# A change to a kernel

A Trainium2 kernel in raw Bass. Each change is traced through the code before it is run; then its result is given, and at the end why.

## The inputs

From the reference program:

~~~python
kernel_name = 'mk_adj_preln_d4_adj_r2_604ab9'
~~~

The reference program's inputs, by name, type and shape:

~~~text
x: float32 [4096, 128]
adj: float32 [4096, 4096]
L0_gnn_W: float32 [128, 128]
L0_gnn_b: float32 [128]
L0_gnn_gamma: float32 [128]
L0_gnn_beta: float32 [128]
L1_gnn_W: float32 [128, 128]
L1_gnn_b: float32 [128]
L2_gnn_W: float32 [128, 128]
L2_gnn_B: float32 [128]
L2_gnn_mu: float32 [1]
L2_gnn_sigma: float32 [1]
L3_gnn_weight: float32 [128, 128]
L3_gnn_bias: float32 [128]
~~~

## The kernel

This version passes the check below. Parts that the changes do not touch are left out, as marked.

~~~python
import concourse.bass as bass
from concourse import mybir
from contextlib import ExitStack
P = 128
N = 4096
PANEL = 512
NP = N // PANEL
B = PANEL // P
NBLK = N // P
TILE_SLOTS = 9
S_SLOTS = 3
KEEP_AT, USE_AT = (0, 2, 3, 5), (-8, -6, -5, -4)
ONES_AHEAD = 2
KEPT_LOAD_AHEAD = 9
Y_SLOTS = 2
MAIN_BANKS, CHAIN_BANKS, SMALL_BANKS = 3, 2, 3
ROW_SUMS_BANK = ("main", 1)
IN, L0, L1A, L1B, L2, L3 = "input", 0, 1, 2, 3, 4
LN_EPS = 1e-5
BN_EPS = 1e-5
DEG_EPS = 1e-6
TINY = 1e-18
CUTOFF = 0.5
LAST_ROW_AFTER = (L0, 0, 4)
HALVED_VISITS = (NP - 1, 2 * NP - 1, 3 * NP - 1)
X_PAIR_BEHIND_VISIT = {NP - 1: 1, 2 * NP - 1: 2, 4 * NP - 1: 3}
FIRST_ROW = ("norm 0 norm 1", "scale 0 transpose 0", "scale 1 support 0", "transpose 1 support 1", "", "", "", "")
INPUT_ORDERS = {0: ("norm",), 4: ("scale", "transpose"), 5: ("support",)}
LN_SLOTS = 8
KEPT = ("x..x..x.",
# ... lines 31 to 34 left out
        "xx...xxx",
        "x..xx..x",
        "x..x...x")
HOLD = 7
def kept_in_dram(i, j):
    return KEPT[i][j] == "x"
def early_layer0(i, j):
    return j == i + 1 and i < 3
STAGES = {
    IN: [(0, "norm"), (0, "scale"), (0, "transpose"), (0, "support")],
    "batch_norm": [(0, "bn_apply"), (2, "untranspose"), (2, "norm"), (3, "scale")],
    L1A: [(2, "dense")],
    L1B: [(1, "dense"), (2, "norm"), (4, "transpose"), (6, "support")],
# ... lines 48 to 50 left out
MAKES = {("batch_norm", "scale"): (L1A, 2), (L1A, "dense"): (L1B, 2),
         (L1B, "support"): (L2, 2), (L2, "norm"): (L3, 1)}
def sweeps():
    up = range(NP)
    fresh_last = lambda i, rest: [*range(i - 1), *rest, *range(max(i - 1, 0), i)]
    rows = [(i, j, False, j <= i or early_layer0(i, j)) for i in up
            for j in ([0] if i == 1 else []) + fresh_last(i, range(NP - 1, i, -1))[:7 if i != 1 else 6] + [i]]
    l0 = [(i, j, True, False) for i in up for j in range(i + 1, NP) if not early_layer0(i, j)]
    l1a = [(i, j, True, False) for j in up for i in (0, 1)] + [(1, 0, False, True)]
    l1a += [(i, j, True, j < i) for i in range(2, NP) for j in fresh_last(i, range(i, NP))]
    turn = [(1, 1), (2, 2), (0, 0), (1, 0), (2, 1), (2, 0)]
    turn += [(i, j) for i in range(3, NP) for j in fresh_last(i, [i])]
    l1b = [(NP - 1 - i, NP - 1 - j, True, j < i) for i, j in turn]
    l2 = [(i, j, True, j < i) for i, j in turn]
    l3 = [(i, j, True, False) for i in up for j in range(i, NP)]
    return [(None, L0, rows), (L0, None, l0), (L1A, L1B, l1a), (L1B, L2, l1b), (L2, L3, l2), (L3, None, l3)]
class Step:
    def __init__(self, kind, layer=None, i=0, j=0, visit=None, k=None, e=None, bank=None, bank_uses=0, bank_free=None,
                 first=False, last=False, operand=None, products=0, ready=None, stages=None,
                 norm=None, ev=None, ev_free=0, rows=None, rows_free=0, ht=None, ht_free=0, ht_e=None,
                 support=None, chain_count=0, main_count=0, n=None):
        self.kind, self.layer = kind, layer
        self.i, self.j, self.visit = i, j, visit
        self.k = k
        self.e, self.bank, self.bank_uses = e, bank, bank_uses
        self.bank_free = bank_free
        self.first, self.last = first, last
        self.operand, self.ready = operand, ready
        self.products, self.stages = products, stages
        self.norm = norm
        self.ev, self.ev_free = ev, ev_free
        self.rows, self.rows_free = rows, rows_free
        self.ht, self.ht_free, self.ht_e = ht, ht_free, ht_e
        self.support = support
        self.chain_count, self.main_count = chain_count, main_count
        self.n = n
class Planner:
    def __init__(self):
        self.steps, self.visits = [], []
        self.tick = 0
        self.count = dict.fromkeys(["product", "main", "chain", "small", "norm", "first_norms", "result", "biased"], 0)
        self.readers = {"ev": [], "rows": [], "ht": []}
        self.open = []
        self.late = []
        self.made_by, self.due, self.made = {}, {}, {}
        self.silu_norms = []
        self.row_adds, self.row_visit = 0, None
        self.groups, self.bank_user = {}, {}
        self.size = {}
    def emit(self, kind, **fields):
        self.steps.append(Step(kind, **fields))
        return self.steps[-1]
    def small(self, kind, **fields):
        e = self.count["small"]
        self.count["small"] += 1
        return self.emit(kind, e=e, bank=e % SMALL_BANKS, bank_uses=e // SMALL_BANKS, **fields)
    def take(self, buffer):
        readers = self.readers[buffer]
        readers.append(None)
        n = len(readers) - 1
        return {buffer: n, buffer + "_free": readers[n - 2] + 1 if n >= 2 else 0}
    def stage(self, panel):
        _, what = panel.stages.pop(0)
        layer, i = panel.layer, panel.i
# ... lines 115 to 125 left out
                s.silu_free = self.silu_norms[s.silu - 2] + 1 if s.silu >= 2 else 0
                self.silu_norms.append(None)
            if layer == L3:
                s.result, s.bias3 = self.count["result"], self.made["bias3"]
                self.count["result"] += 1
        elif what == "untranspose":
            panel.e = self.small("untranspose", layer=layer, i=i, ev=panel.ev, ready=panel.ready).e
            self.readers["ev"][panel.ev] = panel.e
        elif what == "bn_apply":
            ev = self.take("ev")
            panel.ev, panel.ready = ev["ev"], ("bn_applied", i + 1)
            self.emit("bn_apply", i=i, **ev)
        elif what == "norm":
            s = self.emit("norm", layer=layer, i=i, norm=self.count["norm"], rows=None, e=None)
            self.count["norm"] += 1
            if layer == L1B:
                half = self.take("rows")
                panel.rows, s.rows, s.rows_free = half["rows"], half["rows"], half["rows_free"]
            if layer in ("batch_norm", L2):
                s.e = panel.e
            if layer == L1B:
                s.silu, s.biased = panel.silu, panel.biased
                self.silu_norms[s.silu] = s.norm
            panel.norm = s.norm
            made_by = ("norm", s.norm)
        elif what == "scale":
            s = self.emit("scale", layer=layer, i=i, norm=panel.norm)
# ... lines 153 to 168 left out
        if (layer, what) in MAKES:
# ... lines 170 to 172 left out
    def begin(self, layer, i, start, **fields):
        panel = Step("panel", layer=layer, i=i, stages=[(start + d, w) for d, w in STAGES[layer]], **fields)
        self.open.append(panel)
        return panel
# ... lines 177 to 179 left out
        def run(orders):
            words = orders.split()
            while words:
                what, i = words.pop(0), int(words.pop(0))
                if what == "product":
                    j = int(words.pop(0))
                    self.product(visit_of[i, j], L0, i, j, "chain")
                else:
                    assert inputs[i].stages[0][1] == what, (what, i)
                    self.stage(inputs[i])
# ... lines 190 to 218 left out
    def run_due(self):
        for panel in self.open:
            while panel.stages and panel.stages[0][0] <= self.tick:
                self.stage(panel)
        self.open = [p for p in self.open if p.stages]
        ready = [t for t in self.late if self.due.get((t[1], t[3]), 1 << 30) <= self.tick]
        kept = [t for t in self.late if t[0] <= len(self.visits) - (HOLD)]
        if kept or ready:
            for t in ready + [t for t in kept if t not in ready]:
                self.late.remove(t)
                self.product(*t, "chain")
            self.run_due()
    def take_until(self, made, what):
        while what not in made:
            self.stage(next(panel for panel in self.open if panel.stages))
    def need(self, layer, j):
        self.take_until(self.made_by, (layer, j))
    def product(self, v, layer, i, j, kind):
        self.need(layer, j)
        key = (kind, layer, i)
        if key not in self.groups:
            taken = [g.bank for g in self.groups.values()]
            free = [(kind, b) for b in range(MAIN_BANKS if kind == "main" else CHAIN_BANKS)]
            if kind == "chain" and layer == L0:
                free += [("main", MAIN_BANKS - 1)]
            free = [b for b in free if b not in taken]
            bank = min(free, key=lambda b: (b[0] != kind, self.bank_user.get(b, (kind, 0))[1]))
            self.groups[key] = Step("group", bank=bank, products=0, bank_free=self.bank_user.get(bank, (kind, 0)))
        g = self.groups[key]
        g.products += 1
        last = g.products == self.size[key]
        k = self.count["product"]
        self.emit("product", k=k, visit=v, layer=layer, i=i, j=j, bank=g.bank, first=g.products == 1,
                  last=last, bank_free=g.bank_free, operand=self.made_by[layer, j])
        self.count["product"] += 1
        self.tick += 1
        if not last:
            return
        del self.groups[key]
        n = self.count[kind]
        self.count[kind] += 1
        self.bank_user[g.bank] = (kind, n + 1)
        if kind == "chain":
            self.emit("chain_evacuate", layer=layer, i=i, bank=g.bank, k=k, main_count=self.count["main"])
            self.made["partial", layer, i] = n + 1
            if (layer, i) == (L0, NP - 1):
                self.emit("degree_rows_load")
                self.emit("layer0_evacuate", i=i, chain_count=n + 1)
        elif layer == L0:
            self.emit("layer0_evacuate", i=i, bank=g.bank, k=k, chain_count=self.made["partial", layer, i])
        else:
            ev = self.take("ev")
            self.emit("main_evacuate", layer=layer, i=i, bank=g.bank, k=k,
                      chain_count=self.made.get(("partial", layer, i), 0), **ev)
            self.begin(layer, i, self.tick, ready=("main", n), **ev)
# ... lines 274 to 278 left out
        seeds, masks, freed, before = [], [], [], 0
# ... lines 280 to 282 left out
        def place(k, order, step):
            at.setdefault(k, []).append((order, step))
# ... lines 285 to 335 left out
        first, last = {}, {}
# ... lines 337 to 371 left out
            steps += [Step("load", visit=v) for v in loads.get(t, [])]
        self.steps = steps
    def run(self):
        all_sweeps = sweeps()
        for main, chain, tiles in all_sweeps:
            for i, _, m, ch in tiles:
                for key, on in ((("main", main, i), m), (("chain", chain, i), ch)):
                    self.size[key] = self.size.get(key, 0) + on
        for n, (main, chain, tiles) in enumerate(all_sweeps):
            if main == L1A:
                self.layer0_visits = len(self.visits)
            if chain == L0:
                self.first_sweep(tiles)
# ... lines 385 to 393 left out
            for i, j, m, ch in tiles:
                if (main, i, j) == (L0, 2, NP - 1):
                    self.emit("layer3_degrees")
                v = len(self.visits)
                self.visits.append(Step("visit", i=i, j=j))
                if m:
                    self.product(v, main, i, j, "main")
                if (main, i, j) == LAST_ROW_AFTER:
                    self.small("degree_rows")
                    self.product(self.last_row, L0, NP - 1, NP - 1, "chain")
                if ch:
                    if self.due.get((chain, j), 1 << 30) <= self.tick:
                        self.product(v, chain, i, j, "chain")
# ... lines 407 to 415 left out
def graph_layers_kernel(nc, x_in, adj_in, w0, b0, gamma, beta, w1, b1, w2, b2, mu, sigma, w3, b3, out):
    fp32, bf16 = mybir.dt.float32, mybir.dt.bfloat16
    ACT = mybir.ActivationFunctionType
    ALU = mybir.AluOpType
    steps, visits = Planner().run()
    with ExitStack() as ctx:
        def sb(name, shape):
            return ctx.enter_context(nc.sbuf_tensor(name, shape, fp32))
        def sem(name):
            return ctx.enter_context(nc.semaphore(name))
        kept = nc.dram_tensor("kept_weights", [NP, NP, P, B, PANEL], fp32, kind="Internal").ap()
        degrees = nc.dram_tensor("degrees", [NBLK, P], fp32, kind="Internal").ap()
# ... lines 428 to 432 left out
        partial = sb("partial", [P, NP, PANEL])
        row_acc = recips
        degree_rows = weights[:, 0:2].rearrange("p s b n -> p (s b) n")
        operand_of = {L0: operands[1], L1A: operands[0], L1B: operands[1], L2: operands[0], L3: operands[1]}
        support0 = operands[0]
        sums_t = sb("sums_t", [P, 2, PANEL])
# ... lines 439 to 446 left out
        col_vec = sb("col_vec", [P, 2])
        radial_in = sb("radial_in", [1, 2])
        radial = sb("radial", [P, 5])
        ident = sb("ident", [P, P])
# ... lines 451 to 453 left out
        minus_half = sb("minus_half", [P, NBLK])
# ... lines 455 to 459 left out
        ln_stats = sb("ln_stats", [P, B, 6])
        ln_mv = sb("ln_mv", [P, B, 2])
        ln_var = sb("ln_var", [P, LN_SLOTS, B])
        ln_negmean = sb("ln_negmean", [P, LN_SLOTS, B])
        ln_rstd = sb("ln_rstd", [P, LN_SLOTS, B])
        ln_scale = sb("ln_scale", [P, B])
        ln_shift = sb("ln_shift", [P, LN_SLOTS, B])
        bn_stats = sb("bn_stats", [P, NP, 6])
        bn_mv = sb("bn_mv", [P, 2])
        bn_var = sb("bn_var", [P, 1])
        bn_rstd = sb("bn_rstd", [P, 1])
        bn_affine = sb("bn_affine", [P, 3])
        def psum(name):
            return ctx.enter_context(nc.psum_tensor(name, [P, PANEL], fp32))
        banks = {("main", b): psum(f"main_{b}") for b in range(MAIN_BANKS)}
        banks.update({("chain", b): psum(f"chain_{b}") for b in range(CHAIN_BANKS)})
        small = [psum(f"small_{b}") for b in range(SMALL_BANKS)]
        row_sums = banks[ROW_SUMS_BANK][:, 0:NBLK]
        def by_block(ap):
            return ap.rearrange("p (b n) -> p b n", b=B)
# ... lines 480 to 483 left out
        consts_loaded = sem("consts_loaded")
# ... lines 485 to 489 left out
        products_done = sem("products_done")
        small_done = sem("small_done")
        small_taken = [sem(f"small_taken_{b}") for b in range(SMALL_BANKS)]
        main_taken = sem("main_taken")
        chain_taken = sem("chain_taken")
        rows_added = sem("rows_added")
        folds_done = sem("folds_done")
        sums_read = sem("sums_read")
        blocks_added = sem("blocks_added")
        layer0_out = sem("layer0_out")
        bn_applied = sem("bn_applied")
        normed = sem("normed")
        variance_ready = sem("variance_ready")
        rstd_ready = sem("rstd_ready")
        shift_ready = sem("shift_ready")
        degree_ready = sem("degree_ready")
        operand0_ready = sem("operand0_ready")
        degree_line_ready = sem("degree_line_ready")
        degrees_stored = sem("degrees_stored")
        degree_rows_loaded = sem("degree_rows_loaded")
# ... lines 510 to 513 left out
        bn_affine_ready = sem("bn_affine_ready")
# ... lines 515 to 524 left out
        dve_order = sem("dve_order")
        def on_all(v):
            return v.rearrange("(a n) -> a n", a=1).broadcast_to([P, P])
# ... lines 528 to 533 left out
        CONSTS_LOADED = 16 * len(consts)
        CONSTS_MADE = 4
        def wait_loaded(engine, v):
            engine.wait_ge(tile_loaded[visits[v].slot], 16 * visits[v].turn)
        def tile_of(v):
            slot = visits[v].slot
            return tiles[:, slot, :, :] if slot < TILE_SLOTS else weights[:, S_SLOTS - 1, :, :]
        def wait_taken(engine, e):
            engine.wait_ge(small_taken[e % SMALL_BANKS], e // SMALL_BANKS + 1)
        def wait_slot_free(engine, free):
            if free is None:
                return
            if free[0] == "stored":
                engine.wait_ge(weights_stored[free[1]], 16 * free[2])
            else:
                engine.wait_ge(products_done, free[1])
        def wait_weights(engine, ready):
            if ready[0] == "loaded":
                engine.wait_ge(weights_loaded[ready[1]], 16 * ready[2])
            else:
                engine.wait_ge(weights_masked, ready[1])
                if ready[2]:
                    engine.wait_ge(diagonal_cleared, ready[2])
        block = ctx.enter_context(nc.Block())
        @block.sync
        def _(sp):
            def load_x(pair):
                pair_blocks = slice(2 * B * pair, 2 * B * pair + 2 * B)
                sp.dma_start(x[:, pair_blocks, :], x_in[:, pair_blocks, :]).then_inc(x_loaded[pair], 16)
            load_x(0)
            for s in steps:
                if s.kind == "load":
                    v = visits[s.visit]
                    if v.before is not None:
                        old = visits[v.before]
                        if old.k:
                            sp.wait_ge(products_done, old.k)
                        if old.added:
                            sp.wait_ge(rows_added, old.added)
                        if old.radial:
                            sp.wait_ge(weights_masked, old.radial)
                    if s.visit in HALVED_VISITS:
                        halves = [(slice(0, 2), tile_loaded[v.slot]), (slice(2, 4), second_half_loaded[s.visit])]
                    else:
                        halves = [(slice(0, 4), tile_loaded[v.slot])]
                    for part, loaded in halves:
                        sp.dma_start(tile_of(s.visit)[:, part, :], adj_in[v.i, v.j, :, part, :]).then_inc(loaded, 16)
                    if s.visit in X_PAIR_BEHIND_VISIT:
                        load_x(X_PAIR_BEHIND_VISIT[s.visit])
                elif s.kind == "radial_load":
                    sp.wait_ge(weights_stored[s.stored[0]], 16 * s.stored[1])
                    wait_slot_free(sp, s.free)
                    sp.dma_start(weights[:, s.n % S_SLOTS, :, :], kept[s.i, s.j, :, :, :])\
                        .then_inc(weights_loaded[s.n % S_SLOTS], 16)
        @block.gpsimd
        def _(pool):
            nc.gpsimd.memset(ident[:, :], 0.0).then_inc(zeroed, 1)
            nc.gpsimd.memset(ones[:, :], 1.0).then_inc(consts_made, 1)
            nc.gpsimd.memset(tiny[:, :], TINY).then_inc(consts_made, 1)
            nc.gpsimd.memset(minus_half[:, :], -0.5).then_inc(consts_made, 1)
            pool.wait_ge(zeroed, 1)
            nc.gpsimd.affine_select(out=ident[:, :], in_=ident[:, :], compare_op=ALU.not_equal, fill=1.0, base=0,
                                    pattern=[[-1, P]], channel_multiplier=1).then_inc(consts_made, 1)
            pool.wait_ge(consts_made, CONSTS_MADE)
            pool.wait_ge(first_consts_loaded, 32)
            for s in steps:
                if s.kind == "support" and s.layer == IN:
                    wait_taken(pool, s.e)
                    support = support0[:, B * s.i:B * s.i + B, :]
                    nc.gpsimd.tensor_tensor(support, support, bias_rows[:, 2, :].unsqueeze(1).broadcast_to([P, B, P]), ALU.add)\
                        .then_inc(support0_biased, 1)
                elif s.kind == "norm":
                    h = s.norm % LN_SLOTS
                    pool.wait_ge(variance_ready, s.norm + 1)
                    nc.gpsimd.tensor_tensor(ln_rstd[:, h, :], ln_var[:, h, :], minus_half[:, 0:B], ALU.pow)\
                        .then_inc(rstd_ready, 1)
                    if s.layer in (IN, "batch_norm"):
                        pool.wait_ge(rstd_ready, s.norm + 1)
                        nc.gpsimd.tensor_tensor(ln_shift[:, h, :], ln_negmean[:, h, :], ln_rstd[:, h, :], ALU.mult)\
                            .then_inc(shift_ready, 1)
                elif s.kind == "degrees":
                    blocks = slice(B * s.i, B * s.i + B)
                    pool.wait_ge(sums_read, s.i + 1)
                    nc.gpsimd.tensor_tensor(d0[:, blocks], deg_in[:, blocks], minus_half[:, 0:B], ALU.pow)\
                        .then_inc(degree_ready, 1)
                elif s.kind == "layer3_degrees":
                    pool.wait_ge(degree3_in_ready, 1)
                    nc.gpsimd.tensor_tensor(d3[:, :], deg3_in[:, 0, :], minus_half[:, :], ALU.pow)\
                        .then_inc(degree3_raw, 1)
                elif s.kind == "batch_norm":
                    pool.wait_ge(bn_variance_ready, 1)
                    nc.gpsimd.tensor_tensor(bn_rstd[:, :], bn_var[:, :], minus_half[:, 0:1], ALU.pow)\
                        .then_inc(bn_rstd_ready, 1)
                elif s.kind == "radial_mask" and s.i == s.j:
                    pool.wait_ge(weights_masked, s.ready[1])
                    w = weights[:, s.n % S_SLOTS, :, :]
                    nc.gpsimd.affine_select(out=w, in_=w, compare_op=ALU.not_equal, fill=0.0, base=0,
                                            pattern=[[-P, B], [1, PANEL]], channel_multiplier=-1)\
                        .then_inc(diagonal_cleared, 1)
        @block.scalar
        def _(act):
            order = [0]
            def then(ins):
                order[0] += 1
                ins.then_inc(act_order, 1)
                act.wait_ge(act_order, order[0])
# ... lines 640 to 645 left out
            for s in steps:
# ... lines 647 to 672 left out
                elif s.kind == "degree_rows":
                    nc.scalar.activation(degree_line, small[s.bank][0:NBLK, 0:P], ACT.Copy)\
                        .then_inc(small_taken[s.bank], 1)
                    wait_taken(act, s.e)
                    act.dma_start(degrees[:, :], degree_line).then_inc(degrees_stored, 16)
                elif s.kind == "degree_rows_load":
                    act.wait_ge(degrees_stored, 16)
                    act.dma_start(degree_rows.rearrange("p i n -> p (i n)"),
                                  degrees.rearrange("(a n) p -> a (n p)", a=1).broadcast_to([P, N]))\
                        .then_inc(degree_rows_loaded, 16)
                elif s.kind == "scale":
                    h = s.norm % LN_SLOTS
                    act.wait_ge(shift_ready, s.first_norms + 1)
                    if s.layer == IN and s.rows_free:
                        act.wait_ge(small_done, s.rows_free)
                    for b in range(B):
                        to = rows[:, s.rows % 2, b, :] if s.layer == IN else operand_of[L1A][:, B * s.i + b, :]
                        last = nc.scalar.activation(to, x[:, B * s.i + b, :], ACT.Relu, scale=ln_rstd[:, h, b:b + 1],
                                                    bias=ln_shift[:, h, b:b + 1])
                    last.then_inc(normed, 1)
                elif s.kind == "bn_apply":
                    act.wait_ge(bn_affine_ready, 1)
                    if s.ev_free:
                        act.wait_ge(small_done, s.ev_free)
                    nc.scalar.activation(sums_t[:, s.ev % 2, :], partial[:, s.i, :], ACT.Relu,
                                         scale=bn_affine[:, 0:1], bias=bn_affine[:, 2:3]).then_inc(bn_applied, 1)
                elif s.kind == "dense" and s.layer == L1A:
                    silu_table = True
                    wait_taken(act, s.e)
                    to = operand_of[L1B][:, blocks, :]
                    nc.scalar.activation(to, to, ACT.Silu).then_inc(activated, 1)
                elif s.kind == "dense" and s.layer == L1B:
# ... lines 705 to 739 left out
        def _(dve):
            order = [0]
            def then(ins):
                order[0] += 1
                ins.then_inc(dve_order, 1)
                dve.wait_ge(dve_order, order[0])
            def over_blocks(ap):
                return ap.unsqueeze(2).broadcast_to([P, B, P])
            def layer_norm(s, to):
                h = s.norm % LN_SLOTS
                xs = x[:, B * s.i:B * s.i + B, :]
                for b in range(B):
                    last = nc.vector.bn_stats(ln_stats[:, b, :], xs[:, b, :])
                then(last)
                for b in range(B):
                    last = nc.vector.bn_aggr(ln_mv[:, b, :], ln_stats[:, b, :])
                then(last)
                if s.layer in (IN, "batch_norm"):
                    if s.norm >= LN_SLOTS:
                        dve.wait_ge(normed, s.norm - LN_SLOTS + 1)
                    then(nc.vector.tensor_scalar(ln_negmean[:, h, :], ln_mv[:, :, 0], -1.0, None, ALU.mult))
                    nc.vector.tensor_scalar(ln_var[:, h, :], ln_mv[:, :, 1], LN_EPS, None, ALU.add)\
                        .then_inc(variance_ready, 1)
                    return
                nc.vector.tensor_scalar(ln_var[:, h, :], ln_mv[:, :, 1], LN_EPS, None, ALU.add)\
                    .then_inc(variance_ready, 1)
                then(nc.vector.tensor_tensor(scratch[:, s.norm % 2, :, :], xs, over_blocks(ln_mv[:, :, 0]), ALU.subtract))
                dve.wait_ge(rstd_ready, s.norm + 1)
                scale = ln_rstd[:, h, :]
                if s.layer == L2:
                    then(nc.vector.tensor_tensor(ln_scale[:, :], scale, d3[:, B * s.i:B * s.i + B], ALU.mult))
                    scale = ln_scale[:, :]
                nc.vector.scalar_tensor_tensor(out=to, in0=scratch[:, s.norm % 2, :, :], scalar=0.0, in1=over_blocks(scale),
                                               op0=ALU.max, op1=ALU.mult).then_inc(normed, 1)
            def add_bias(to, s, n):
                dve.wait_ge(small_done, s.e + 1)
                return nc.vector.tensor_tensor(to, by_block(small[s.bank][:, :]),
                                               bias_rows[:, n, :].unsqueeze(1).broadcast_to([P, B, P]), ALU.add)
            dve.wait_ge(consts_made, CONSTS_MADE)
            for s in steps:
# ... lines 780 to 804 left out
                elif s.kind == "layer3_degrees":
# ... lines 806 to 809 left out
                        .then_inc(degree3_in_ready, 1)
                    dve.wait_ge(degree3_raw, 1)
                    then(nc.vector.tensor_tensor(d3[:, :], d3[:, :], deg3_in[:, 1, :], ALU.mult))
                    dve.wait_ge(consts_loaded, CONSTS_LOADED)
                elif s.kind == "layer0_evacuate":
                    part = partial[:, s.i, :]
                    dve.wait_ge(chain_taken, s.chain_count)
                    if s.k is not None:
                        dve.wait_ge(products_done, s.k + 1)
                        nc.vector.tensor_tensor(part, banks[s.bank][:, :], part, ALU.add)\
                            .then_inc(main_taken, 1)
                        dve.wait_ge(main_taken, s.i + 1)
                    dve.wait_ge(degree_rows_loaded, 16)
                    then(nc.vector.tensor_tensor(part, part, degree_rows[:, s.i, :], ALU.mult))
                    nc.vector.bn_stats(bn_stats[:, s.i, :], part).then_inc(layer0_out, 1)
                elif s.kind == "batch_norm":
                    dve.wait_ge(layer0_out, NP)
                    then(nc.vector.bn_aggr(bn_mv[:, :], bn_stats[:, :, :].rearrange("p n s -> p (n s)")))
                    nc.vector.tensor_scalar(bn_var[:, :], bn_mv[:, 1:2], BN_EPS, None, ALU.add)\
                        .then_inc(bn_variance_ready, 1)
                    dve.wait_ge(bn_rstd_ready, 1)
                    dve.wait_ge(consts_loaded, CONSTS_LOADED)
                    then(nc.vector.tensor_tensor(bn_affine[:, 0:1], bn_rstd[:, :], col_vec[:, 0:1], ALU.mult))
                    then(nc.vector.tensor_tensor(bn_affine[:, 1:2], bn_mv[:, 0:1], bn_affine[:, 0:1], ALU.mult))
                    nc.vector.tensor_tensor(bn_affine[:, 2:3], col_vec[:, 1:2], bn_affine[:, 1:2], ALU.subtract)\
                        .then_inc(bn_affine_ready, 1)
                    dve.wait_ge(small_done, s.e + 1)
                    then(nc.vector.tensor_copy(radial[:, 0:2], small[s.bank][:, P:P + 2]))
                    then(nc.vector.reciprocal(radial[:, 2:3], radial[:, 0:1]))
                    then(nc.vector.tensor_scalar(radial[:, 3:4], radial[:, 1:2], radial[:, 1:2], -2.0, ALU.mult, ALU.mult))
                    nc.vector.reciprocal(radial[:, 4:5], radial[:, 3:4]).then_inc(radial_ready, 1)
                    nc.vector.tensor_copy(bias3[:, :], small[s.bank][:, 0:P]).then_inc(small_taken[s.bank], 1)
                elif s.kind == "main_evacuate":
                    dve.wait_ge(products_done, s.k + 1)
                    if s.ev_free:
                        dve.wait_ge(small_done, s.ev_free)
                    to = sums_t[:, s.ev % 2, :]
                    if s.chain_count:
                        dve.wait_ge(chain_taken, s.chain_count)
                        nc.vector.tensor_tensor(to, banks[s.bank][:, :], partial[:, s.i, :], ALU.add)\
                            .then_inc(main_taken, 1)
                    else:
                        nc.vector.tensor_copy(to, banks[s.bank][:, :]).then_inc(main_taken, 1)
                elif s.kind == "norm":
                    xs = x[:, blocks, :]
                    if s.layer == IN and s.i % 2 == 0:
                        dve.wait_ge(x_loaded[s.i // 2], 16)
                    if s.e is not None:
                        dve.wait_ge(small_done, s.e + 1)
                        nc.vector.tensor_tensor(xs, xs, by_block(small[s.e % SMALL_BANKS][:, :]), ALU.add)\
                            .then_inc(small_taken[s.e % SMALL_BANKS], 1)
                        wait_taken(dve, s.e)
                    if s.layer == L1B:
                        dve.wait_ge(activated, s.biased + 1)
                        then(nc.vector.tensor_tensor(xs, xs, silu[:, s.silu % 2, :, :], ALU.add))
                    if s.layer == L1B:
                        if s.rows_free:
                            dve.wait_ge(small_done, s.rows_free)
                        layer_norm(s, rows[:, s.rows % 2, :, :])
                    elif s.layer == L2:
# ... lines 870 to 914 left out
        def _(pe):
            def wait_operand(made_by):
                what, n = made_by
                if what == "small":
                    wait_taken(pe, n)
                elif what == "activated":
                    pe.wait_ge(activated, n + 1)
                elif what == "norm":
                    pe.wait_ge(normed, n + 1)
            def wait_sums(ready):
                what, n = ready
                if what == "main":
                    pe.wait_ge(main_taken, n + 1)
                else:
                    pe.wait_ge(bn_applied, n)
            pe.wait_ge(consts_made, CONSTS_MADE)
            pe.wait_ge(first_consts_loaded, 32)
            for s in steps:
                if s.bank_uses:
                    pe.wait_ge(small_taken[s.bank], s.bank_uses)
                if s.kind == "product":
                    if s.layer == L2:
                        wait_weights(pe, s.ready)
                        moving = weights[:, s.n % S_SLOTS, :, :]
                    else:
                        wait_loaded(pe, s.visit)
                        if s.visit in HALVED_VISITS:
                            pe.wait_ge(second_half_loaded[s.visit], 16)
                        moving = tile_of(s.visit)
                    if s.layer == L3 and s.i == s.j:
                        pe.wait_ge(ones_added, B * s.ones)
                    wait_operand(s.operand)
                    group, evacuations = s.bank_free
                    if s.first and s.bank == ROW_SUMS_BANK:
                        pe.wait_ge(sums_read, NP)
                    if s.first and evacuations:
                        pe.wait_ge(main_taken if group == "main" else chain_taken, evacuations)
                    bank = banks[s.bank]
                    for b in range(B):
                        if s.layer == L0:
                            pe.wait_ge(operand0_ready, B * s.operand[1] + b + 1)
                        last = nc.tensor.matmul(bank[:, :], operand_of[s.layer][:, B * s.j + b, :], moving[:, b, :],
                                                start=s.first and b == 0, stop=s.last and b == B - 1)
                    last.then_inc(products_done, 1)
                elif s.kind == "dense":
                    wait_sums(s.ready)
                    for b in range(B):
                        last = nc.tensor.matmul(small[s.bank][:, b * P:b * P + P],
                                                sums_t[:, s.ev % 2, b * P:b * P + P],
                                                w_sb[:, 3 if s.layer == L3 else 1, :], start=True, stop=True)
                    last.then_inc(small_done, 1)
                elif s.kind == "untranspose":
                    wait_sums(s.ready)
                    for b in range(B):
                        last = nc.tensor.transpose(small[s.bank][:, b * P:b * P + P],
                                                   sums_t[:, s.ev % 2, b * P:b * P + P], ident[:, :])
                    last.then_inc(small_done, 1)
                elif s.kind == "transpose":
                    pe.wait_ge(normed, s.norm + 1)
                    for b in range(B):
                        last = nc.tensor.transpose(small[s.bank][:, b * P:b * P + P], rows[:, s.rows % 2, b, :],
                                                   ident[:, :])
                    last.then_inc(small_done, 1)
                elif s.kind == "support":
                    w = 0 if s.layer == IN else 2
                    wait_taken(pe, s.ht_e)
                    for b in range(B):
                        last = nc.tensor.matmul(small[s.bank][:, b * P:b * P + P],
# ... lines 983 to 1000 left out
_INS = ["x", "adj", "L0_gnn_W", "L0_gnn_b", "L0_gnn_gamma", "L0_gnn_beta", "L1_gnn_W", "L1_gnn_b", "L2_gnn_W",
        "L2_gnn_B", "L2_gnn_mu", "L2_gnn_sigma", "L3_gnn_weight", "L3_gnn_bias"]
_OUTS = [((4096, 128), "float32")]
def kernel(**inputs):
# ... lines 1005 to 1010 left out
    for name in _INS:
# ... lines 1012 to 1017 left out
        args.append(nc.dram_tensor(f"in_{name}_dram", a.shape, _mybir.dt.from_np(a.dtype), kind="ExternalInput").ap())
    for i, (shape, dtype) in enumerate(_OUTS):
        dt = _mybir.dt.from_np(_np.dtype(dtype))
        args.append(nc.dram_tensor(f"out_{i}_dram", shape, dt, kind="ExternalOutput").ap())
# ... lines 1022 to 1026 left out
~~~

## The check

Each version is built for the chip and then run in the instruction-level simulator with its race detector on. The run must end, and the outputs must be finite and agree with the reference within bounds. A version can fail by a data race, a semaphore race, a deadlock, NaN or inf, wrong values, a read of memory that it has not written, or a refusal by the build. The simulator fills memory that was never written with NaN and refuses most reads of bytes that still belong to an earlier tile.

## Change 1, to the kernel above

~~~diff
--- before.py
+++ after.py
@@ -38,6 +38,8 @@
 HOLD = 7
 def kept_in_dram(i, j):
     return KEPT[i][j] == "x"
+def held_to_the_end(i):
+    return i == NP - 2
 def early_layer0(i, j):
     return j == i + 1 and i < 3
 STAGES = {
@@ -84,6 +86,7 @@
         self.support = support
         self.chain_count, self.main_count = chain_count, main_count
         self.n = n
+        self.held = False
 class Planner:
     def __init__(self):
         self.steps, self.visits = [], []
@@ -129,6 +132,8 @@
                 s.result, s.bias3 = self.count["result"], self.made["bias3"]
                 self.count["result"] += 1
         elif what == "untranspose":
+            if layer == "batch_norm" and i == 0:
+                panel.e_first = self.small("untranspose_first", layer=layer, i=i, ev=panel.ev).e
             panel.e = self.small("untranspose", layer=layer, i=i, ev=panel.ev, ready=panel.ready).e
             self.readers["ev"][panel.ev] = panel.e
         elif what == "bn_apply":
@@ -143,6 +148,8 @@
                 panel.rows, s.rows, s.rows_free = half["rows"], half["rows"], half["rows_free"]
             if layer in ("batch_norm", L2):
                 s.e = panel.e
+            if layer == "batch_norm" and i == 0:
+                s.e_first = panel.e_first
             if layer == L1B:
                 s.silu, s.biased = panel.silu, panel.biased
                 self.silu_norms[s.silu] = s.norm
@@ -258,7 +265,10 @@
         n = self.count[kind]
         self.count[kind] += 1
         self.bank_user[g.bank] = (kind, n + 1)
-        if kind == "chain":
+        if kind == "chain" and layer == L0 and held_to_the_end(i):
+            s = self.emit("layer0_evacuate", i=i, bank=g.bank, k=k, chain_count=n + 1)
+            s.held = True
+        elif kind == "chain":
             self.emit("chain_evacuate", layer=layer, i=i, bank=g.bank, k=k, main_count=self.count["main"])
             self.made["partial", layer, i] = n + 1
             if (layer, i) == (L0, NP - 1):
@@ -375,7 +385,8 @@
         all_sweeps = sweeps()
         for main, chain, tiles in all_sweeps:
             for i, _, m, ch in tiles:
-                for key, on in ((("main", main, i), m), (("chain", chain, i), ch)):
+                held = main == L0 and held_to_the_end(i)
+                for key, on in ((("main", main, i), m and not held), (("chain", chain, i), ch), (("chain", L0, i), held)):
                     self.size[key] = self.size.get(key, 0) + on
         for n, (main, chain, tiles) in enumerate(all_sweeps):
             if main == L1A:
@@ -397,7 +408,7 @@
                 v = len(self.visits)
                 self.visits.append(Step("visit", i=i, j=j))
                 if m:
-                    self.product(v, main, i, j, "main")
+                    self.product(v, main, i, j, "chain" if main == L0 and held_to_the_end(i) else "main")
                 if (main, i, j) == LAST_ROW_AFTER:
                     self.small("degree_rows")
                     self.product(self.last_row, L0, NP - 1, NP - 1, "chain")
@@ -498,6 +509,11 @@
         blocks_added = sem("blocks_added")
         layer0_out = sem("layer0_out")
         bn_applied = sem("bn_applied")
+        first_applied = sem("first_applied")
+        first_variance = sem("first_variance")
+        first_rstd = sem("first_rstd")
+        first_shift = sem("first_shift")
+        first_scaled = sem("first_scaled")
         normed = sem("normed")
         variance_ready = sem("variance_ready")
         rstd_ready = sem("rstd_ready")
@@ -554,6 +570,9 @@
                 engine.wait_ge(weights_masked, ready[1])
                 if ready[2]:
                     engine.wait_ge(diagonal_cleared, ready[2])
+        def first_half_first(s):
+            return s.layer == "batch_norm" and s.i == 0
+        HALF = B // 2
         block = ctx.enter_context(nc.Block())
         @block.sync
         def _(sp):
@@ -604,6 +623,20 @@
                         .then_inc(support0_biased, 1)
                 elif s.kind == "norm":
                     h = s.norm % LN_SLOTS
+                    if first_half_first(s):
+                        pool.wait_ge(first_variance, 1)
+                        nc.gpsimd.tensor_tensor(ln_rstd[:, h, 0:HALF], ln_var[:, h, 0:HALF], minus_half[:, 0:HALF], ALU.pow)\
+                            .then_inc(first_rstd, 1)
+                        pool.wait_ge(first_rstd, 1)
+                        nc.gpsimd.tensor_tensor(ln_shift[:, h, 0:HALF], ln_negmean[:, h, 0:HALF], ln_rstd[:, h, 0:HALF],
+                                                ALU.mult).then_inc(first_shift, 1)
+                        pool.wait_ge(variance_ready, s.norm + 1)
+                        nc.gpsimd.tensor_tensor(ln_rstd[:, h, HALF:B], ln_var[:, h, HALF:B], minus_half[:, 0:HALF], ALU.pow)\
+                            .then_inc(rstd_ready, 1)
+                        pool.wait_ge(rstd_ready, s.norm + 1)
+                        nc.gpsimd.tensor_tensor(ln_shift[:, h, HALF:B], ln_negmean[:, h, HALF:B], ln_rstd[:, h, HALF:B],
+                                                ALU.mult).then_inc(shift_ready, 1)
+                        continue
                     pool.wait_ge(variance_ready, s.norm + 1)
                     nc.gpsimd.tensor_tensor(ln_rstd[:, h, :], ln_var[:, h, :], minus_half[:, 0:B], ALU.pow)\
                         .then_inc(rstd_ready, 1)
@@ -682,10 +715,15 @@
                         .then_inc(degree_rows_loaded, 16)
                 elif s.kind == "scale":
                     h = s.norm % LN_SLOTS
+                    if first_half_first(s):
+                        act.wait_ge(first_shift, 1)
+                        for b in range(HALF):
+                            nc.scalar.activation(operand_of[L1A][:, b, :], x[:, b, :], ACT.Relu, scale=ln_rstd[:, h, b:b + 1],
+                                                 bias=ln_shift[:, h, b:b + 1]).then_inc(first_scaled, 1)
                     act.wait_ge(shift_ready, s.first_norms + 1)
                     if s.layer == IN and s.rows_free:
                         act.wait_ge(small_done, s.rows_free)
-                    for b in range(B):
+                    for b in range(HALF if first_half_first(s) else 0, B):
                         to = rows[:, s.rows % 2, b, :] if s.layer == IN else operand_of[L1A][:, B * s.i + b, :]
                         last = nc.scalar.activation(to, x[:, B * s.i + b, :], ACT.Relu, scale=ln_rstd[:, h, b:b + 1],
                                                     bias=ln_shift[:, h, b:b + 1])
@@ -694,8 +732,14 @@
                     act.wait_ge(bn_affine_ready, 1)
                     if s.ev_free:
                         act.wait_ge(small_done, s.ev_free)
-                    nc.scalar.activation(sums_t[:, s.ev % 2, :], partial[:, s.i, :], ACT.Relu,
-                                         scale=bn_affine[:, 0:1], bias=bn_affine[:, 2:3]).then_inc(bn_applied, 1)
+                    if s.i == 0:
+                        nc.scalar.activation(sums_t[:, s.ev % 2, 0:HALF * P], partial[:, s.i, 0:HALF * P], ACT.Relu,
+                                             scale=bn_affine[:, 0:1], bias=bn_affine[:, 2:3]).then_inc(first_applied, 1)
+                        nc.scalar.activation(sums_t[:, s.ev % 2, HALF * P:PANEL], partial[:, s.i, HALF * P:PANEL], ACT.Relu,
+                                             scale=bn_affine[:, 0:1], bias=bn_affine[:, 2:3]).then_inc(bn_applied, 1)
+                    else:
+                        nc.scalar.activation(sums_t[:, s.ev % 2, :], partial[:, s.i, :], ACT.Relu,
+                                             scale=bn_affine[:, 0:1], bias=bn_affine[:, 2:3]).then_inc(bn_applied, 1)
                 elif s.kind == "dense" and s.layer == L1A:
                     silu_table = True
                     wait_taken(act, s.e)
@@ -745,6 +789,22 @@
                 dve.wait_ge(dve_order, order[0])
             def over_blocks(ap):
                 return ap.unsqueeze(2).broadcast_to([P, B, P])
+            def first_panel_by_halves(s):
+                h = s.norm % LN_SLOTS
+                for half, e, signal in ((slice(0, HALF), s.e_first, first_variance), (slice(HALF, B), s.e, variance_ready)):
+                    xs = x[:, half, :]
+                    dve.wait_ge(small_done, e + 1)
+                    nc.vector.tensor_tensor(xs, xs, by_block(small[e % SMALL_BANKS][:, :])[:, half, :], ALU.add)\
+                        .then_inc(small_taken[e % SMALL_BANKS], 1)
+                    wait_taken(dve, e)
+                    for b in range(half.start, half.stop):
+                        last = nc.vector.bn_stats(ln_stats[:, b, :], x[:, b, :])
+                    then(last)
+                    for b in range(half.start, half.stop):
+                        last = nc.vector.bn_aggr(ln_mv[:, b, :], ln_stats[:, b, :])
+                    then(last)
+                    nc.vector.tensor_scalar(ln_negmean[:, h, half], ln_mv[:, half, 0], -1.0, None, ALU.mult)
+                    nc.vector.tensor_scalar(ln_var[:, h, half], ln_mv[:, half, 1], LN_EPS, None, ALU.add).then_inc(signal, 1)
             def layer_norm(s, to):
                 h = s.norm % LN_SLOTS
                 xs = x[:, B * s.i:B * s.i + B, :]
@@ -813,26 +873,33 @@
                     dve.wait_ge(consts_loaded, CONSTS_LOADED)
                 elif s.kind == "layer0_evacuate":
                     part = partial[:, s.i, :]
-                    dve.wait_ge(chain_taken, s.chain_count)
-                    if s.k is not None:
+                    if s.held:
+                        dve.wait_ge(degree_rows_loaded, 16)
                         dve.wait_ge(products_done, s.k + 1)
-                        nc.vector.tensor_tensor(part, banks[s.bank][:, :], part, ALU.add)\
-                            .then_inc(main_taken, 1)
-                        dve.wait_ge(main_taken, s.i + 1)
-                    dve.wait_ge(degree_rows_loaded, 16)
-                    then(nc.vector.tensor_tensor(part, part, degree_rows[:, s.i, :], ALU.mult))
+                        nc.vector.tensor_tensor(part, banks[s.bank][:, :], degree_rows[:, s.i, :], ALU.mult)\
+                            .then_inc(chain_taken, 1)
+                        dve.wait_ge(chain_taken, s.chain_count)
+                    else:
+                        dve.wait_ge(chain_taken, s.chain_count)
+                        if s.k is not None:
+                            dve.wait_ge(products_done, s.k + 1)
+                            nc.vector.tensor_tensor(part, banks[s.bank][:, :], part, ALU.add)\
+                                .then_inc(main_taken, 1)
+                            dve.wait_ge(main_taken, s.i + 1)
+                        dve.wait_ge(degree_rows_loaded, 16)
+                        then(nc.vector.tensor_tensor(part, part, degree_rows[:, s.i, :], ALU.mult))
                     nc.vector.bn_stats(bn_stats[:, s.i, :], part).then_inc(layer0_out, 1)
                 elif s.kind == "batch_norm":
                     dve.wait_ge(layer0_out, NP)
                     then(nc.vector.bn_aggr(bn_mv[:, :], bn_stats[:, :, :].rearrange("p n s -> p (n s)")))
                     nc.vector.tensor_scalar(bn_var[:, :], bn_mv[:, 1:2], BN_EPS, None, ALU.add)\
                         .then_inc(bn_variance_ready, 1)
+                    dve.wait_ge(consts_loaded, CONSTS_LOADED)
+                    then(nc.vector.tensor_scalar(bn_affine[:, 1:2], bn_mv[:, 0:1], col_vec[:, 0:1], -1.0, ALU.mult, ALU.mult))
                     dve.wait_ge(bn_rstd_ready, 1)
-                    dve.wait_ge(consts_loaded, CONSTS_LOADED)
-                    then(nc.vector.tensor_tensor(bn_affine[:, 0:1], bn_rstd[:, :], col_vec[:, 0:1], ALU.mult))
-                    then(nc.vector.tensor_tensor(bn_affine[:, 1:2], bn_mv[:, 0:1], bn_affine[:, 0:1], ALU.mult))
-                    nc.vector.tensor_tensor(bn_affine[:, 2:3], col_vec[:, 1:2], bn_affine[:, 1:2], ALU.subtract)\
-                        .then_inc(bn_affine_ready, 1)
+                    nc.vector.tensor_tensor(bn_affine[:, 0:1], bn_rstd[:, :], col_vec[:, 0:1], ALU.mult)
+                    nc.vector.tensor_scalar(bn_affine[:, 2:3], bn_affine[:, 1:2], bn_rstd[:, :], col_vec[:, 1:2],
+                                            ALU.mult, ALU.add).then_inc(bn_affine_ready, 1)
                     dve.wait_ge(small_done, s.e + 1)
                     then(nc.vector.tensor_copy(radial[:, 0:2], small[s.bank][:, P:P + 2]))
                     then(nc.vector.reciprocal(radial[:, 2:3], radial[:, 0:1]))
@@ -854,6 +921,11 @@
                     xs = x[:, blocks, :]
                     if s.layer == IN and s.i % 2 == 0:
                         dve.wait_ge(x_loaded[s.i // 2], 16)
+                    if first_half_first(s):
+                        if s.norm >= LN_SLOTS:
+                            dve.wait_ge(normed, s.norm - LN_SLOTS + 1)
+                        first_panel_by_halves(s)
+                        continue
                     if s.e is not None:
                         dve.wait_ge(small_done, s.e + 1)
                         nc.vector.tensor_tensor(xs, xs, by_block(small[s.e % SMALL_BANKS][:, :]), ALU.add)\
@@ -943,7 +1015,9 @@
                         moving = tile_of(s.visit)
                     if s.layer == L3 and s.i == s.j:
                         pe.wait_ge(ones_added, B * s.ones)
-                    wait_operand(s.operand)
+                    by_half = s.layer == L1A and s.first and s.i == s.j == 0
+                    if not by_half:
+                        wait_operand(s.operand)
                     group, evacuations = s.bank_free
                     if s.first and s.bank == ROW_SUMS_BANK:
                         pe.wait_ge(sums_read, NP)
@@ -953,6 +1027,10 @@
                     for b in range(B):
                         if s.layer == L0:
                             pe.wait_ge(operand0_ready, B * s.operand[1] + b + 1)
+                        if by_half and b < HALF:
+                            pe.wait_ge(first_scaled, b + 1)
+                        elif by_half and b == HALF:
+                            wait_operand(s.operand)
                         last = nc.tensor.matmul(bank[:, :], operand_of[s.layer][:, B * s.j + b, :], moving[:, b, :],
                                                 start=s.first and b == 0, stop=s.last and b == B - 1)
                     last.then_inc(products_done, 1)
@@ -963,9 +1041,15 @@
                                                 sums_t[:, s.ev % 2, b * P:b * P + P],
                                                 w_sb[:, 3 if s.layer == L3 else 1, :], start=True, stop=True)
                     last.then_inc(small_done, 1)
+                elif s.kind == "untranspose_first":
+                    pe.wait_ge(first_applied, 1)
+                    for b in range(HALF):
+                        last = nc.tensor.transpose(small[s.bank][:, b * P:b * P + P],
+                                                   sums_t[:, s.ev % 2, b * P:b * P + P], ident[:, :])
+                    last.then_inc(small_done, 1)
                 elif s.kind == "untranspose":
                     wait_sums(s.ready)
-                    for b in range(B):
+                    for b in range(HALF if first_half_first(s) else 0, B):
                         last = nc.tensor.transpose(small[s.bank][:, b * P:b * P + P],
                                                    sums_t[:, s.ev % 2, b * P:b * P + P], ident[:, :])
                     last.then_inc(small_done, 1)
~~~

### Trace

1. Hunks in order.
- `held_to_the_end(i)`: true for row 6 only. `Step.held` defaults to False.
- `stage`: batch_norm panel 0 gets an extra small step `untranspose_first`; its norm step gets `e_first`.
- `product`: the chain group of L0 row 6 ends in a held `layer0_evacuate`. `run` changes sizes, and row 6's l0 product becomes kind "chain".
- Five new semaphores, `first_half_first`, `HALF` = 2.
- Pool: halves of `ln_rstd`, `ln_shift`.
- ACT: `scale` and `bn_apply` in halves.
- DVE: `first_panel_by_halves`, the held branch, and reordered `bn_affine` arithmetic.
- PE: `by_half` product, `untranspose_first`, and the rest of `untranspose`.

2. Group size of row 6. In `rows`, flag `j <= i or early_layer0` gives j = 0..6, so 7 chain products. In `l0`, row 6 has one tile, (6,7); `held` adds 1, total 8, and `m and not held` adds 0 to main. The call passes "chain", so key ("chain", L0, 6) continues its group, and `g.products == 8` falls on (6,7), the last l0 visit. Counts agree.

3. Does the longer group leave no bank for others? Chain L0 groups may take chain 0, chain 1 or main 2. Row 5's last visit (47) is released before row 7 begins at 56. Rows 6 and 7 are then open together on two chain banks. l0's main rows open one at a time and have main banks. Row 7 closes after (0,4), row 6 at the end. `min(free)` is nonempty along this path. `first_sweep` is partly left out.

4. `main_taken`. Layer 0 main evacuations are now rows 0..5, with `dve.wait_ge(main_taken, s.i + 1)` asking for 1..6, matching. `count["main"]` is 6 afterwards, so L1A's first `ready=("main", 6)` asks for 7. No off-by-one.

5. `chain_taken`. Rows 0..5 and 7 make counts 1..7; held is n+1 = 8. The engine of `chain_evacuate` is in a left-out range. If it is ACT, two engines increment this semaphore. Is the eighth ordered after the seventh? Row 7's `layer0_evacuate` precedes held on DVE and waits `chain_taken >= 7`. Is the ninth after the eighth? An L1B chain product needs operands made after `bn_apply`, which waits `bn_affine_ready`, and DVE raises that after held. Both sides are ordered by waits, whichever engine evacuates.

6. The held body waits `degree_rows_loaded` 16 and `products_done >= k+1`, then multiplies PSUM by `degree_rows` into `part`: one PSUM input, one SBUF input, legal on VectorE. Could `degree_rows_load` wait on held? It is emitted when row 7 ends, earlier in l0, so no cycle. `part` has no earlier partial to add, since all eight products are in the bank. `dve.wait_ge(chain_taken, 8)` separates the write from `bn_stats`; the Trainium skill says the VectorE drain alone does not make a same-engine read-after-write safe, and this wait supplies the cover. `layer0_out` still reaches 8. `degree_rows` is again last read by row 6's evacuation, as before. The slot reuse decisions are in left-out `radial_steps`.

7. `untranspose_first`. It takes e, `untranspose` takes e+1, emitted consecutively, so the two sit in different small banks. PE waits `small_taken[s.bank]` for earlier uses, then `first_applied >= 1`, and writes blocks 0,1 from columns 0..255 of `sums_t`, exactly what ACT's first half wrote. `untranspose` waits `bn_applied >= 1` and writes blocks 2,3. `small_done` gains one per small step, so `e + 1` stays exact. `readers["ev"]` records the later e, which covers both reads. Could DVE read unwritten PSUM blocks? It takes `[:, half, :]`: 0:2 of bank e_first, 2:4 of bank e. Each has been written. Both banks are released, by `.then_inc(small_taken[e % SMALL_BANKS], 1)`.

8. DVE halves. batch_norm i=0 has norm 8 and h = 0; `normed >= 1` is waited first, so IN panel 0's reads of slot 0 are over. The x add is followed by `wait_taken(dve, e)`, stats by `then(last)`, aggregates by `then(last)`. `ln_negmean` has lost its own `then`, and only `ln_var` signals. Can Pool see negmean unfinished? The Trainium skill states VectorE's queue is strict FIFO, and semaphore updates attached to an engine instruction fire on its completion; the op before is drained before the next starts. The printed ACT loop that raises `normed` relies on the same final-op signal. `ln_var` does not read `ln_negmean`. Second-half writes to `ln_stats` and `ln_mv` hit blocks 2,3 only.

9. The `continue` skips the rest of the norm branch; batch_norm's normal path there is add and `layer_norm`, both replaced. Lines 870 on are partly unseen, but the printed early return of `layer_norm` shows nothing else owed: `variance_ready` rises once, to 9.

10. Pool. `first_variance` 1, then pow on 0:2, wait `first_rstd`, multiply, `first_shift`. Then `variance_ready >= 9`, pow on 2:4, `rstd_ready` to 9, wait, multiply, `shift_ready`. Each main semaphore gains exactly one, so later norms keep their counts. `minus_half[:, 0:2]` is a written constant.

11. ACT scale. After `first_shift`, blocks 0,1 go to `operands[0]`, each raising `first_scaled`; blocks 2,3 follow `shift_ready`, last raises `normed`. DVE meanwhile adds into x blocks 2,3, ACT reads 0,1: disjoint. Does the early write of `operands[0]` overtake `support0` readers? `first_shift` lies after all `layer0_out`, hence after the L0 products and the scaling that fed them. Closed.

12. PE `by_half`. The first L1A tile is (0,0), `first` True. b=0 waits 1, b=1 waits 2, b=2 waits `wait_operand`, with ("norm", 8) giving `normed >= 9`. Accumulation flags are unchanged. (1,0) takes the normal wait, with blocks 0,1 also complete.

13. Batch norm algebra: [1] = -mean·gamma, kept by `then`; [0] = rstd·gamma; [2] = [1]·rstd + beta. This equals the former shift. [2] reads [1], not the unsynchronised [0]; `bn_affine_ready` on the later op covers both. The pointer scalars are both fp32. `consts_loaded` now precedes `col_vec`'s first read. `bn_rstd_ready` still guards both rstd reads, and Pool's pow needs only `bn_variance_ready`, already raised: no cycle.

14. Weighing: no fault followed from any step. The riskiest new access is the held evacuation with its shared `chain_taken`, closed by row 7's wait for 7 and held's own `dve.wait_ge(chain_taken, s.chain_count)`; next is Pool's read of `ln_negmean`, closed by VectorE order and the signal on `ln_var`. Left-out planner lines keep some doubt. The version is expected to pass.

Verdict before the run: it passes the check (chance of passing: 84 in 100).

### Result

The version passed the check. It also gave the right result on a Trainium2 chip.

## Why change 1 passed

A near version failed with a data race:

~~~text
PsumBankConflict: PSUM bank conflict (core 0): PE WRITE(small_0) and the earlier DVE READ(small_0) both use PSUM bank 5, partitions 0-31, and nothing orders them: the earlier instruction is DVE instruction #197 and engine PE is only synchronized with DVE instructions through #191.
Prior Instruction I-2385 : DVE TensorTensor wait:S[first_untransposed]>=1 out=[dt.float32@x_set:[[4096, 128], [1, 256]]] in=[dt.float32@x_set:[[4096, 128], [1, 256]], dt.float32@small_0_set:[[512, 128], [1, 256]]] op=AluOpType.add  update:S[dve_order]++1
[cut]
~~~

From that version to this one (the hunks that bear on the fault; one other is left out):

~~~diff
--- before.py
+++ after.py
@@ -133,4 +133,6 @@
                 self.count["result"] += 1
         elif what == "untranspose":
+            if layer == "batch_norm" and i == 0:
+                panel.e_first = self.small("untranspose_first", layer=layer, i=i, ev=panel.ev).e
             panel.e = self.small("untranspose", layer=layer, i=i, ev=panel.ev, ready=panel.ready).e
             self.readers["ev"][panel.ev] = panel.e
@@ -147,4 +149,6 @@
             if layer in ("batch_norm", L2):
                 s.e = panel.e
+            if layer == "batch_norm" and i == 0:
+                s.e_first = panel.e_first
             if layer == L1B:
                 s.silu, s.biased = panel.silu, panel.biased
@@ -789,15 +792,10 @@
             def first_panel_by_halves(s):
                 h = s.norm % LN_SLOTS
-                for half, arrived, count, signal in ((slice(0, HALF), first_untransposed, 1, first_variance),
-                                                     (slice(HALF, B), small_done, s.e + 1, variance_ready)):
+                for half, e, signal in ((slice(0, HALF), s.e_first, first_variance), (slice(HALF, B), s.e, variance_ready)):
                     xs = x[:, half, :]
-                    dve.wait_ge(arrived, count)
-                    from_psum = by_block(small[s.e % SMALL_BANKS][:, :])[:, half, :]
-                    last = nc.vector.tensor_tensor(xs, xs, from_psum, ALU.add)
-                    if half.stop == B:
-                        last.then_inc(small_taken[s.e % SMALL_BANKS], 1)
-                        wait_taken(dve, s.e)
-                    else:
-                        then(last)
+                    dve.wait_ge(small_done, e + 1)
+                    nc.vector.tensor_tensor(xs, xs, by_block(small[e % SMALL_BANKS][:, :])[:, half, :], ALU.add)\
+                        .then_inc(small_taken[e % SMALL_BANKS], 1)
+                    wait_taken(dve, e)
                     for b in range(half.start, half.stop):
                         last = nc.vector.bn_stats(ln_stats[:, b, :], x[:, b, :])
@@ -1044,11 +1042,11 @@
                                                 w_sb[:, 3 if s.layer == L3 else 1, :], start=True, stop=True)
                     last.then_inc(small_done, 1)
+                elif s.kind == "untranspose_first":
+                    pe.wait_ge(first_applied, 1)
+                    for b in range(HALF):
+                        last = nc.tensor.transpose(small[s.bank][:, b * P:b * P + P],
+                                                   sums_t[:, s.ev % 2, b * P:b * P + P], ident[:, :])
+                    last.then_inc(small_done, 1)
                 elif s.kind == "untranspose":
-                    if first_half_first(s):
-                        pe.wait_ge(first_applied, 1)
-                        for b in range(HALF):
-                            last = nc.tensor.transpose(small[s.bank][:, b * P:b * P + P],
-                                                       sums_t[:, s.ev % 2, b * P:b * P + P], ident[:, :])
-                        last.then_inc(first_untransposed, 1)
                     wait_sums(s.ready)
                     for b in range(HALF if first_half_first(s) else 0, B):
~~~

The weak place is the split of batch_norm panel 0. PE transposes its second half while DVE may still be adding the first half from PSUM. `panel.e_first = self.small("untranspose_first", ...)` gives the first half its own use number. `self.small` sets `bank=e % SMALL_BANKS`; two consecutive numbers modulo 3 give two different banks. Each add raises `small_taken` of its own bank, and the next use of that bank waits in `pe.wait_ge(small_taken[s.bank], s.bank_uses)`.

The near version put both halves into `small[s.bank]` of one step. After `last.then_inc(first_untransposed, 1)`, PE waited only for `bn_applied` before writing blocks 2 and 3. The message names a DVE TensorTensor that waits for `first_untransposed`, reads `[1, 256]` of small_0 and raises only `dve_order`, which the printed PE lines never wait on. The PE write is not printed as an instruction, but the code leaves only the second-half transpose: the first half precedes that DVE read, and every later use of the bank waits for `small_taken`. Disjoint columns do not help: by the Trainium skill's PSUM page, a collision is per bank and quadrant, not per address. That page reports `PSUM_COLLISION` and wrong data on trn2 for such overlaps; the near version on a chip: not run.

The trace in hindsight. The forecast was right. Step 7 decided it: consecutive small uses, two banks, `small_taken` per bank. It asked about unwritten blocks rather than a PE write against a DVE read, and step 14 ranked `chain_taken` and `ln_negmean` above this spot.

Step 8 is false in "the op before is drained before the next starts": the VectorE page calls the DRAIN a start-to-start gap, not a data-visibility fence, and says that an op that is not held starts earlier. Queue order and the signal on `ln_var` remain; the detector and the chip run raised nothing there.

Recounted and correct: 7 + 1 products, `main_taken` 6 then 7, `chain_taken` 8, `normed` 9. Steps 3, 6, 9 and 12 partly rested on left-out planner or DVE lines; the pass settles those doubts for this schedule.

To carry over. When one PSUM result is split so that a reader starts on the first half early, check whether the writer's second half goes to the same bank. Disjoint columns of one bank and quadrant are not enough: it needs another bank or quadrant, or a wait on the reader.
